# A change to a kernel

A Trainium2 kernel in raw Bass. Each change is traced through the code before it is run; then its result is given, and at the end why.

## The inputs

The reference program's inputs, by name, type and shape:

~~~text
L0_attn_x: float32 [8, 256, 256]
L0_attn_Wq: float32 [256, 256]
L0_attn_Wk: float32 [64, 256]
L0_attn_Wv: float32 [64, 256]
L0_attn_memory: float32 [64, 64]
L0_attn_memory_norm: float32 [64, 1]
L0_attn_memory_weight: float32 [1]
L0_ffn_gate_W_packed: int32 [2048, 128]
L0_ffn_gate_scales: float32 [2048, 8]
L0_ffn_up_W_packed: int32 [2048, 128]
L0_ffn_up_scales: float32 [2048, 8]
L0_ffn_down_W_packed: int32 [256, 1024]
L0_ffn_down_scales: float32 [256, 64]
L1_attn_Wq: float32 [256, 256]
L1_attn_Wk: float32 [256, 256]
L1_attn_Wv: float32 [256, 256]
L1_attn_Wo: float32 [256, 256]
L1_attn_conv_w: float32 [256, 1, 4]
L1_attn_conv_b: float32 [256]
L1_attn_ig_w: float32 [256, 256]
L1_attn_ig_b: float32 [256]
L1_attn_og_w: float32 [256, 256]
L1_attn_og_b: float32 [256]
L1_attn_gamma_w: float32 [16, 256]
L1_attn_gamma_b: float32 [16]
L1_attn_vn_g: float32 [16]
L1_attn_vn_b: float32 [16]
L1_attn_gn_g: float32 [256]
L1_attn_gn_b: float32 [256]
L1_attn_mn_g: float32 [16]
L1_attn_mn_b: float32 [16]
L1_ffn_w1: float32 [704, 256]
L1_ffn_w2: float32 [704, 256]
L1_ffn_w3: float32 [256, 704]
~~~

## The kernel

This version passes the check below. Parts that the changes do not touch are left out, as marked.

~~~python
from contextlib import ExitStack
import concourse.bass as bass
from concourse import mybir
ALU = mybir.AluOpType
ACT = mybir.ActivationFunctionType
AX_X = mybir.AxisListType.X
# ... lines 7 to 12 stand in the diff
KC = D // P
BATCH, SEQ = 8, 256
TOK = BATCH * SEQ
TILES = TOK // P
GROUPS = 4
GT = TOK // GROUPS
TPG = GT // P
BPG = BATCH // GROUPS
EPS = 1e-5
HEADS, QPK, DH = 8, 4, 8
DKV = HEADS * DH
SCALE = float(DH) ** -0.5
UNITS = BPG * HEADS
QKV = D + P + DKV
ROWS = 4 * 3 * DH
# ... lines 28 to 34 stand in the diff
def prime(nc, semaphores):
    with nc.Block() as block:
        @block.sync
        def _(sp):
            for s in semaphores:
                sp.sem_inc(s, START)
def layer0_attention(nc, stack, dram, keep):
    X, ident = keep["X"], keep["ident"]
    with ExitStack() as ctx:
        def sb(name, shape, dt=F32):
            return ctx.enter_context(nc.sbuf_tensor(name, shape, dt))
# ... lines 46 to 51 left out
        w_raw = sb("w_raw", [P, KC, QKV])
# ... lines 53 to 60 left out
        xn_hi = sb("xn_hi", [P, KC, GT], F32R)
        xn_lo = sb("xn_lo", [P, KC, GT], F32R)
        q_hi = sb("q_hi", [P, 2, GT], F32R)
        q_lo = sb("q_lo", [P, 2, GT], F32R)
# ... lines 65 to 70 stand in the diff
        K = sb("K", [P, HEADS, GT], F32R)
        V = sb("V", [P, TPG, HEADS, 32])
# ... lines 73 to 75 left out
        o_sb = sb("o_sb", [P, 2, 512])
        o_rec = sb("o_rec", [P, 16])
# ... lines 78 to 89 stand in the diff
        T4, NS = TPG, 4 * UNITS
        PAIRS = UNITS // 2
        @block.sync
        def _(sp):
            sp.dma_start(X[:], dram["x"].rearrange("(n p) d -> p n d", p=P)).then_inc(S["xloaded"], 16)
            sp.dma_start(const[:], dram["const"]).then_inc(S["loaded"], 16)
            sp.dma_start(w_raw[:], dram["wqkv"]).then_inc(S["loaded"], 16)
            sp.wait_ge(S["zeroed"], 1)
            for j in range(2):
# ... lines 99 to 105 stand in the diff
                sp.dma_start(keep["xall_lo"][:, :, bass.ds(at, GT)].bitcast(F32), xn_lo[:].bitcast(F32)).then_inc(S["xn_saved"], 16)
                for u in range(UNITS):
                    h, b = divmod(u, BPG)
                    row = ROWS + 2 * (h % 4)
                    sp.wait_ge(S["max_split"], START + i * UNITS + u + 1)
                    for part in range(2):
# ... lines 112 to 114 left out
                        ).then_inc(S["max_placed"], 16)
# ... lines 116 to 172 left out
        def _(dve):
# ... lines 174 to 181 left out
            dve.tensor_tensor(w_lo[:], w_raw[:], w_hi[:].bitcast(F32), ALU.subtract).then_inc(S["w_ready"], 1)
# ... lines 183 to 193 left out
            with dve.Fori(0, GROUPS) as i:
# ... lines 195 to 233 left out
                for t in range(TPG):
                    am = banks[6 + t % 2][:, 0:2 * 2 * (DKV + 1)].rearrange("p (q n) -> p q n", n=DKV + 1)
                    dve.wait_ge(S["mem_mm"], START + i * TPG + t + 1)
                    if t == 0:
                        dve.wait_ge(S["mem_done"], START + i * 3 * TPG)
                    else:
                        dve.wait_ge(S["mem_done"], START + i * 3 * TPG + 3 * t)
                    dve.reciprocal(a_rec[:], am[:, :, DKV]).then_inc(S["mem_done"], 1)
                    dve.wait_ge(S["mem_done"], START + i * 3 * TPG + 3 * t + 1)
                    dve.tensor_tensor(a_mem[:].rearrange("p (q n) -> p q n", n=DKV), am[:, :, 0:DKV],
                                      a_rec[:].rearrange("p (q n) -> p q n", n=1).to_broadcast([P, 4, DKV]),
                                      ALU.mult).then_inc(S["mem_done"], 1)
                    dve.wait_ge(S["mem_done"], START + i * 3 * TPG + 3 * t + 2)
# ... lines 247 to 252 stand in the diff
                        dve.wait_ge(S["max_placed"], START + i * 32 * UNITS + 32 * (u - 1))
                    else:
                        dve.wait_ge(S["max_placed"], START + i * 32 * UNITS)
                    if u >= 2:
                        dve.wait_ge(S["st_done"], START + i * NS + 4 * (u - 1))
                    dve.tensor_copy(max_parts[:, u % 2, 0, :], banks[6][0:8, 0:P]).then_inc(S["sem_w"], 1)
                    dve.wait_ge(S["sem_w"], TILES + i * UNITS + u + 1)
                    dve.tensor_tensor(max_parts[:, u % 2, 1, :], banks[6][0:8, 0:P], max_parts[:, u % 2, 0, :].bitcast(F32),
                                      ALU.subtract).then_inc(S["max_split"], 1)
                for slot in range(-2, UNITS + 2):
                    u = slot + 2
                    if u < UNITS:
                        for j in range(4):
                            dve.wait_ge(S["s_done"], START + i * NS + 4 * u + j + 1)
                            if j == 0 and u >= 2:
                                dve.wait_ge(S["max_turned"], START + i * UNITS + u - 1)
                            dve.tensor_reduce(neg_max[:, u % 2, 2 * j:2 * j + 2], banks[j % 2][:].rearrange("p (s n) -> p s n", s=2),
                                              AX_X, ALU.max, negate=True).then_inc(S["max_done"], 1)
                            if j == 1 and u >= 1:
# ... lines 272 to 277 stand in the diff
                        dve.wait_ge(S["o_turned"], START + i * PAIRS + pr + 1)
                        dve.wait_ge(S["o_normed"], START + i * 5 * PAIRS + 5 * pr)
                        dve.reciprocal(o_rec[:], banks[7][:].rearrange("p (g c) -> p g c", c=32)[:, :, DH]).then_inc(S["o_normed"], 1)
                        dve.wait_ge(S["o_normed"], START + i * 5 * PAIRS + 5 * pr + 1)
# ... lines 282 to 291 left out
                dve.scalar_tensor_tensor(out=xg, in0=att[:], scalar=mw[:, 3:4], in1=xg, op0=ALU.mult, op1=ALU.add).then_inc(S["x_updated"], 1)
# ... lines 293 to 412 left out
MLP = 2048
PAIRS_N = MLP // (2 * P)
WORDS = 3 * D
CHUNKS = MLP // P
def layer0_mlp(nc, dram, keep):
    X, ident, x_hi, x_lo = keep["X"], keep["ident"], keep["xall_hi"], keep["xall_lo"]
# ... lines 419 to 428 stand in the diff
        gelu = sb("gelu", [P, 2, GT])
        hid = sb("hid", [P, 2, GT])
        hid_hi = sb("hid_hi", [P, 2, GT], F32R)
        hid_lo = sb("hid_lo", [P, 2, GT], F32R)
# ... lines 433 to 443 stand in the diff
        def _(sp):
# ... lines 445 to 469 stand in the diff
        @block.gpsimd
        def _(pool):
            for a in range(PAIRS_N):
                pool.wait_ge(S["w_hi_done"], a + 1)
                pool.tensor_tensor(w_lo[:, a, :, :], w[:, a % 2, :, :], w_hi[:, a, :, :].bitcast(F32), ALU.subtract).then_inc(S["w_lo_done"], 1)
        @block.vector
        def _(dve):
            def turn(i, first):
                def hidden(c):
                    dve.wait_ge(S["gelu_done"], START + i * C + c + 1)
                    dve.wait_ge(S["up_done"], START + i * C + c + 1)
                    if c >= 2:
                        dve.wait_ge(S["hid_lo_done"], START + i * C + c - 1)
                    dve.tensor_tensor(hid[:, c % 2, :], gelu[:, c % 2, :], up_b[c % 2][:], ALU.mult).then_inc(S["hid_done"], 1)
# ... lines 484 to 497 left out
                    dve.tensor_tensor(xt, turn_b[t % 2][:, 0:D], xt, ALU.add).then_inc(S["x_updated"], 1)
# ... lines 499 to 576 left out
PAD = TAPS - 1
FFN, FFN_CHUNKS = 704, 6
C2_E, C2_CENTER, C2_COL = 0, P, 2 * P
N_CONST2 = 2 * P + 2
W_QK, W_V, W_IO, W_G, W_COLS = 0, 2 * D, 3 * D, 5 * D, 6 * D
G16, G256 = 4 * L1_DH, 2 * D
N_LOADS = 16
PAIR_HEADS = 2 * L1_HEADS
def layer1(nc, dram, keep, out):
    X, ident = keep["X"], keep["ident"]
    with ExitStack() as ctx:
        def sb(name, shape, dt=F32):
            return ctx.enter_context(nc.sbuf_tensor(name, shape, dt))
# ... lines 590 to 601 left out
        vn_g, vn_b, mn_g, mn_b = (par[:, L1_DH * n:L1_DH * n + L1_DH].rearrange("p (a d) -> p a d", a=1)
                                  .to_broadcast([P, PAIR_HEADS, L1_DH]) for n in range(4))
        gn_g, gn_b = par[:, G16:G16 + D], par[:, G16 + D:G16 + 2 * D]
        gn_g2, gn_b2 = (x.rearrange("p (a d) -> p a d", a=1).to_broadcast([P, BPG, D]) for x in (gn_g, gn_b))
# ... lines 606 to 616 left out
        with ExitStack() as prep:
            def tmp(name, shape, dt=F32):
                return prep.enter_context(nc.sbuf_tensor(name, shape, dt))
            w_raw = tmp("l1_raw", [P, KC, W_COLS])
# ... lines 621 to 632 left out
            def each(ap, n=L1_HEADS):
                return ap.rearrange("p (h a) -> p h a", a=1).to_broadcast([P, n, L1_DH])
# ... lines 635 to 667 left out
                pool.tensor_tensor(w_lo[:], w_raw[:], w_hi[:].bitcast(F32), ALU.subtract).then_inc(once["w_lo_done"], 1)
                pool.tensor_tensor(wo_lo[:], wo_raw[:], wo_hi[:].bitcast(F32), ALU.subtract).then_inc(once["w_lo_done"], 1)
# ... lines 670 to 678 left out
            def _(dve):
                for t in range(TILES):
                    dve.bn_stats(stats[:, t, :], X[:, t, :]).then_inc(once["stats_done"], 1)
                for t in range(TILES):
                    dve.wait_ge(once["stats_done"], t + 1)
                    ins = dve.bn_aggr(mv[:, t, :], stats[:, t, :])
# ... lines 685 to 717 left out
        xn_hi = sb("l1_xn_hi", [P, KC, GT], F32R)
        xn_lo = sb("l1_xn_lo", [P, KC, GT], F32R)
        xpad = sb("xpad", [P, KC, BPG, PAD + SEQ])
# ... lines 721 to 724 left out
        qk = sb("qk", [P, 2, TPG, D])
        sq = sb("sq", [P, BPG, 3, 2, D])
        ss = sb("ss", [P, BPG, 3 * PAIR_HEADS])
        rq = sb("rq", [P, BPG, PAIR_HEADS])
        q_kept = sb("q_kept", [P, TPG, D])
        vn = sb("vn", [P, TPG, D])
        gates = sb("gates", [P, 2, TPG, D])
# ... lines 732 to 743 left out
        hid = sb("l1_hid", [P, 2, GT])
        h_hi = sb("h_hi", [P, FFN_CHUNKS, GT], F32R)
# ... lines 746 to 761 stand in the diff
        block = ctx.enter_context(nc.Block())
        counted = dict.fromkeys(PER, 0)
        def inc(ins, name, by=1):
            counted[name] += by
            ins.then_inc(S[name], by)
        def pair(b):
            return slice(2 * b, 2 * b + 2)
        def flat(ap):
            return ap.rearrange("p a d -> p (a d)")
        def heads(ap):
            return ap.rearrange("p a (h d) -> p (a h) d", d=L1_DH)
        def turned(ap):
            return ap.rearrange("p (k n) -> p k n", k=KC)
        def each(ap):
            return ap.rearrange("p (h a) -> p h a", a=1).to_broadcast([P, PAIR_HEADS, L1_DH])
        def waiter(engine, g):
            def wait(name, k):
                engine.wait_ge(S[name], START + g * PER[name] + k)
            return wait
        def turns(engine, turn):
# ... lines 782 to 784 left out
            with engine.Fori(0, GROUPS - 1) as i:
                turn(i, i + 1)
# ... lines 787 to 792 stand in the diff
                at = sp.snap(i * GT)
                for b in range(BPG):
                    sp.wait_ge(S["res_done"], START + i * PER["res_done"] + b + 1)
                    inc(sp.dma_start(out[bass.ds(at + SEQ * b, SEQ), :].rearrange("(a p) d -> p a d", p=P), res[:, b, :, :]), f"stored{b}", 16)
            for n in range(2):
                sp.wait_ge(S[f"stored{n}"], START + 16 * GROUPS)
        @block.gpsimd
# ... lines 800 to 841 stand in the diff
                        wait("conv_sig", k + 1)
                        inc(pool.tensor_tensor(cs[:, k, :], cv[:, k, :], cs[:, k, :], ALU.mult), "xc_done")
# ... lines 844 to 879 stand in the diff
            act.wait_ge(pad_zeroed, 1)
            def turn(late, early):
                def xn_high(b):
                    wait = waiter(act, early)
                    wait("xn_turned", b + 1)
                    if b == 0:
# ... lines 886 to 892 stand in the diff
                def projected(t):
                    wait = waiter(act, early)
# ... lines 895 to 901 stand in the diff
                    wait = waiter(act, early)
# ... lines 903 to 911 stand in the diff
                    wait = waiter(act, early)
                    wait("hid_done", c + 1)
                    if c == 0:
                        wait("down_done", 0)
                    inc(act.activation(h_hi[:, c, :], hid[:, c % 2, :], ACT.Copy), "h_hi_done")
# ... lines 917 to 925 left out
                def decays(m):
                    wait = waiter(act, early)
                    wait("gamma_done", m + 1)
                    if m == 0:
                        wait("scan_done", 0)
                    inc(act.activation(decay[:, m, :], banks[m][:], ACT.Sigmoid, bias=gamma_b[:, m:m + 1]), "decay_done")
# ... lines 932 to 938 stand in the diff
                def gate(t):
# ... lines 940 to 947 stand in the diff
                    wait("mem_centered", b + 1)
                    inc(act.activation(osq[:, b, :], banks[4 + b][:], ACT.Square), "mem_sq")
                def output_squared(b):
                    wait = waiter(act, late)
                    wait("cen_done", b + 1)
                    inc(act.activation(osq[:, b, :], flat(o[:, pair(b), :]), ACT.Square), "cen_sq")
                def output_high(b):
                    wait = waiter(act, late)
                    wait("o_turned", b + 1)
# ... lines 957 to 967 left out
                if early is not None:
# ... lines 969 to 974 left out
                    hidden(2)
                    convolved()
# ... lines 977 to 987 stand in the diff
                    gate(1)
# ... lines 989 to 999 left out
        def _(dve):
            def turn(late, early):
                links = [0, 0]
                def link(ins, g, which):
                    links[which] += 1
                    inc(ins, ("roots", "roots_late")[which])
                    waiter(dve, g)(("roots", "roots_late")[which], links[which])
                def inverse_root(x, g, which, done):
# ... lines 1008 to 1010 left out
                    for step in range(3):
                        link(dve.tensor_tensor(t, x, y, ALU.mult), g, which)
                        link(dve.scalar_tensor_tensor(out=t, in0=t, scalar=-0.5, in1=y, op0=ALU.mult, op1=ALU.mult), g, which)
                        ins = dve.scalar_tensor_tensor(out=x if step == 2 else y, in0=t, scalar=1.5, in1=y, op0=ALU.add, op1=ALU.mult)
# ... lines 1015 to 1018 left out
                def normalise():
                    wait = waiter(dve, early)
                    wait("xn_turned", 0)
                    for t in range(TPG):
                        at = early * TPG + t
                        one = slice(at, at + 1) if isinstance(early, int) else bass.ds(at, 1)
                        x = flat(X[:, one, :]).rearrange("p (j k) -> p k j", k=KC)
                        inc(dve.tensor_scalar(xn[:, t, :, :], x, mv[:, one, 0], rstd[:, one], ALU.subtract, ALU.mult), "xn_ready")
                def convolve():
# ... lines 1028 to 1031 left out
                    for tap in range(TAPS):
                        for k in range(KC):
                            src = xpad[:, k, :, tap:tap + SEQ]
                            dst = cv[:, k, :].rearrange("p (b s) -> p b s", b=BPG)
                            if tap == 0:
                                ins = dve.tensor_scalar(dst, src, conv[:, k, 0:1], conv[:, k, TAPS:TAPS + 1], ALU.mult, ALU.add)
                            else:
                                wait("conv_step", n - 1)
                                ins = dve.scalar_tensor_tensor(out=dst, in0=src, scalar=conv[:, k, tap:tap + 1], in1=dst, op0=ALU.mult, op1=ALU.add)
                            inc(ins, "conv_step")
# ... lines 1042 to 1048 stand in the diff
                        wait("v_sq", b + 1)
                        inc(dve.tensor_reduce(ss[:, b, :], sq[:, b, :, :, :].rearrange("p c a (h d) -> p (c a h) d", d=L1_DH), AX_X, ALU.add), "ss_summed")
# ... lines 1051 to 1057 left out
                    for b in range(BPG):
                        inc(dve.tensor_tensor(heads(vn[:, pair(b), :]), heads(turned(banks[b][:])), each(ss[:, b, 2 * PAIR_HEADS:]), ALU.mult), "vn_done")
                def hidden(c):
# ... lines 1061 to 1072 stand in the diff
                    at = early * TPG + 2 * b
                    x = X[:, slice(at, at + 2) if isinstance(early, int) else bass.ds(at, 2), :]
                    inc(dve.tensor_tensor(x, x, turned(banks[6 + b][:]), ALU.add), "mlp_done")
                def scan(b):
                    wait = waiter(dve, late)
                    wait("b_turned", b + 1)
                    wait("decay_done", KC)
                    wait("mem_centered", 0)
                    for m in range(KC):
                        ins = dve.tensor_tensor_scan(mem[:, m, SEQ * b:SEQ * b + SEQ], decay[:, m, SEQ * b:SEQ * b + SEQ],
                                                     banks[4 + b][:, SEQ * m:SEQ * m + SEQ], 0.0, ALU.mult, ALU.add)
                    inc(ins, "scan_done")
                def memory_normed():
# ... lines 1086 to 1093 left out
                    wait("o_turned", 0)
                    for b in range(BPG):
# ... lines 1096 to 1102 stand in the diff
                                                 op0=ALU.mult, op1=ALU.add), "cen_done")
                def output_normed():
                    wait = waiter(dve, late)
                    for b in range(BPG):
                        wait("cen_sq", b + 1)
                        inc(dve.tensor_reduce(s2[:, b, :], osq[:, b, :].rearrange("p (h d) -> p h d", d=L1_DH), AX_X, ALU.add), "s2_done")
                    wait("s2_done", BPG)
                    wait("q_kept", 1)
# ... lines 1111 to 1114 left out
                    inc(dve.tensor_tensor(s2[:], s2[:], rq[:], ALU.mult), "ro_done")
                    wait("ro_done", 1)
                    for b in range(BPG):
                        inc(dve.tensor_tensor(heads(o[:, pair(b), :]), heads(o[:, pair(b), :]), each(s2[:, b, :]), ALU.mult), "on_done")
# ... lines 1119 to 1122 left out
                def residual(b):
# ... lines 1124 to 1126 left out
                    at = late * TPG + 2 * b
# ... lines 1128 to 1134 left out
                    memory_normed()
                if early is not None:
# ... lines 1137 to 1157 stand in the diff
                    output_low(1)
                    residual(1)
# ... lines 1160 to 1164 left out
        def _(pe):
# ... lines 1166 to 1176 left out
            def turn(late, early):
                def xn_turn(b):
                    wait = waiter(pe, early)
                    wait("xn_ready", 2 * b + 2)
                    wait("decay_done", 0)
                    for t in range(2 * b, 2 * b + 2):
                        for k in range(KC):
                            mm = pe.transpose(banks[b][:, SEQ * k + P * (t % 2):SEQ * k + P * (t % 2) + P], xn[:, t, k, :], ident[:])
                    inc(mm, "xn_turned")
# ... lines 1186 to 1192 stand in the diff
                        wait("gates_done", 0)
                    inc(product(banks[2 + t % 2][:], rows(xn_hi, xn_lo, t), cols(W_QK, W_V)), "qk_done")
                def value(b):
                    wait = waiter(pe, early)
                    wait("xpad_done", b + 1)
                    for t in range(2 * b, 2 * b + 2):
                        mm = product(banks[b][:, D * (t % 2):D * (t % 2) + D], rows(xn_hi, xn_lo, t), cols(W_V, W_IO))
                    inc(mm, "v_done")
                def ffn_up(c):
# ... lines 1202 to 1208 stand in the diff
                    for bank, w in ((6, w1), (7, w2)):
                        n = 0
                        for x in (xn_hi, xn_lo):
                            for k in range(KC):
                                mm = pe.matmul(banks[bank][:], w[:, k, P * c:P * c + P], x[:, k, :], start=(n == 0), stop=(n == 3))
                                n += 1
                    inc(mm, "up_done")
# ... lines 1216 to 1223 stand in the diff
                        for n, h in enumerate((h_hi, h_lo)):
                            for c in range(FFN_CHUNKS):
                                mm = pe.matmul(dst, h[:, c, P * t:P * t + P], w3[:, c, :], start=(n == 0 and c == 0), stop=(n == 1 and c == FFN_CHUNKS - 1))
                    inc(mm, "down_done")
                def gamma(m):
                    wait = waiter(pe, early)
                    wait("xc_lo_done", KC)
                    wait("vn_done", m + 1)
                    inc(product(banks[m][:], cols(W_G + P * m, W_G + P * m + P), [lambda k, x=x: x[:, k, :] for x in (xc_hi, xc_lo)]), "gamma_done")
                def gate(t):
# ... lines 1234 to 1237 left out
                    else:
                        wait("gates_done", t - 1)
                    bank = banks[2 + t % 2][:]
                    product(bank, rows(xc_hi, xc_lo, t), cols(W_IO, W_G), last=False)
# ... lines 1242 to 1248 stand in the diff
                            mm = pe.transpose(banks[4 + b][:, SEQ * m + P * (t % 2):SEQ * m + P * (t % 2) + P], vn[:, t, P * m:P * m + P], ident[:])
                    inc(mm, "b_turned")
                def center_rows(b):
# ... lines 1252 to 1255 left out
                            mm = pe.matmul(banks[4 + b][:, D * (t % 2) + P * m:D * (t % 2) + P * m + P], mem[:, m, P * t:P * t + P], center, start=True, stop=True)
# ... lines 1257 to 1263 stand in the diff
                    inc(mm, "o_turned")
# ... lines 1265 to 1285 left out
                if early is not None:
# ... lines 1287 to 1289 left out
                    ffn_up(1)
                    query_key(3)
# ... lines 1292 to 1299 stand in the diff
                    gate(1)
# ... lines 1301 to 1317 left out
def build(nc, dram, out):
    with ExitStack() as stack:
        def sb(name, shape, dt=F32):
            return stack.enter_context(nc.sbuf_tensor(name, shape, dt))
        keep = {
# ... lines 1323 to 1327 left out
        with nc.Block() as block:
            @block.vector
            def _(dve):
                dve.memset(keep["eps"][:], EPS).then_inc(start, 1)
# ... lines 1332 to 1337 stand in the diff
        layer1(nc, dram, keep, out)
# ... lines 1339 to 1397 left out
def kernel(**inputs):
# ... lines 1399 to 1402 left out
    arrays, dram = {}, {}
    for name, a in layouts(inputs, np).items():
        a = np.ascontiguousarray(a)
        arrays[f"in_{name}"] = a
        dram[name] = nc.dram_tensor(f"in_{name}", a.shape, mybir.dt.from_np(a.dtype), kind="ExternalInput").ap()
# ... lines 1408 to 1411 left out
~~~

## The check

Each version is built for the chip and then run in the instruction-level simulator with its race detector on. The run must end, and the outputs must be finite and agree with the reference within bounds. A version can fail by a data race, a semaphore race, a deadlock, NaN or inf, wrong values, a read of memory that it has not written, or a refusal by the build. The simulator fills memory that was never written with NaN and refuses most reads of bytes that still belong to an earlier tile.

## Change 1, to the kernel above

~~~diff
--- before.py
+++ after.py
@@ -7,6 +7,7 @@
 F32 = mybir.dt.float32
 F32R = mybir.dt.float32r
 I32 = mybir.dt.int32
+U16 = mybir.dt.uint16
 F8 = mybir.dt.float8e4
 P = 128
 D = 256
@@ -28,7 +29,7 @@
 C_ID, C_SELQ, C_SELK, C_COL = 0, P, P + 8 * P, P + 16 * P
 NCONST = C_COL + 6
 START = 1
-IN_LOOPS_0 = """k_b_done k_parts_done max_done max_placed max_split max_turned mem_done mem_mm o_normed o_turned
+IN_LOOPS_0 = """codes_loaded decoded k_b_done k_parts_done max_done max_placed max_split max_turned mem_done mem_mm o_normed o_turned
     probs_done proj pv_copied pv_done q_exp_done q_lo_done s_done sel_act sel_dve selected sigma_done
     st_done v_done x_updated xn_hi_done xn_lo_done xn_ready xn_saved xn_turned""".split()
 IN_LOOPS_1 = """down_step gate_done gelu_done hid_done hid_hi_done hid_lo_done up_done x_updated y_done y_turned""".split()
@@ -65,6 +66,7 @@
         q_tanh = sb("q_tanh", [P, 2, GT])
         q_rec = sb("q_rec", [P, 2, GT])
         sigma = sb("sigma", [P, 2, GT])
+        codes = [w_raw[:].rearrange("p k n -> p (k n)")[:, 0:WORDS].bitcast(I32), sb("codes", [P, WORDS], I32)[:]]
         k_b = sb("k_b", [P, GT], F32R)
         k_parts = sb("k_parts", [P, GT], F32R)
         Q = sb("Q", [P, 2, BPG, QPK, SEQ], F32R)
@@ -78,12 +80,13 @@
         att = sb("att", [P, TPG, D])
         a_rec = sb("a_rec", [P, 4])
         a_mem = sb("a_mem", [P, D])
+        code_part = sb("code_part", [P, WORDS], I32)
         banks = [ctx.enter_context(nc.psum_tensor(f"bank{n}", [P, 512], F32)) for n in range(8)]
         names = """loaded xloaded const_ready zeroed sem_w w_hi_done w_ready mv_ready std_ready rstd_ready mw_exp mw_ready
             xn_ready xn_turned xn_hi_done xn_lo_done xn_saved
             proj q_exp_done q_hi_done q_lo_done k_b_done k_parts_done v_done sigma_done
             selected sel_act sel_dve mem_mm mem_done s_done max_done max_turned max_split max_placed
-            st_done probs_done pv_done pv_copied o_turned o_normed x_updated""".split()
+            st_done probs_done pv_done pv_copied o_turned o_normed x_updated codes_loaded decoded""".split()
         S = {n: sem(f"a_{n}") for n in names}
         prime(nc, [S[n] for n in IN_LOOPS_0])
         block = ctx.enter_context(nc.Block())
@@ -99,7 +102,11 @@
                 sp.dma_start(mem2[64 * j:64 * j + 64, j, 0:DKV], dram["memory"]).then_inc(S["loaded"], 16)
                 sp.dma_start(mem2[64 * j:64 * j + 64, j, DKV:DKV + 1], dram["memory_norm"]).then_inc(S["loaded"], 16)
             sp.dma_start(mw[:, 0:1], dram["memory_weight"].rearrange("(a b) -> a b", a=1).partition_broadcast(P)).then_inc(S["loaded"], 16)
+            sp.wait_ge(S["w_ready"], 1)
             with sp.Fori(0, GROUPS) as i:
+                sp.wait_ge(S["decoded"], START + i * 10)
+                for n in range(2):
+                    sp.dma_start(codes[n], dram["codes"][:, bass.ds(i * 2 + n, 1), :].rearrange("p a n -> p (a n)")).then_inc(S["codes_loaded"], 16)
                 at = sp.snap(i * GT)
                 sp.wait_ge(S["xn_lo_done"], START + i * T4 + T4)
                 sp.dma_start(keep["xall_hi"][:, :, bass.ds(at, GT)].bitcast(F32), xn_hi[:].bitcast(F32)).then_inc(S["xn_saved"], 16)
@@ -247,6 +254,19 @@
                     xt = X[:, bass.ds(i * TPG + t, 1), :].rearrange("p a d -> p (a d)")
                     dve.scalar_tensor_tensor(out=xt, in0=a_mem[:], scalar=mw[:, 2:3], in1=xt,
                                              op0=ALU.mult, op1=ALU.add).then_inc(S["mem_done"], 1)
+                def decode(n):
+                    c, part = codes[n], code_part[:]
+                    done = START + i * 10 + 5 * n
+                    dve.wait_ge(S["codes_loaded"], START + i * 32 + 32)
+                    dve.tensor_scalar(part, c, 4, 0xF00, ALU.logical_shift_left, ALU.bitwise_and).then_inc(S["decoded"], 1)
+                    dve.wait_ge(S["decoded"], done + 1)
+                    dve.scalar_tensor_tensor(out=c, in0=c, scalar=0xF, in1=part, op0=ALU.bitwise_and, op1=ALU.bitwise_or).then_inc(S["decoded"], 1)
+                    dve.wait_ge(S["decoded"], done + 2)
+                    dve.tensor_scalar(part, c, 0x808, 4, ALU.bitwise_and, ALU.logical_shift_left).then_inc(S["decoded"], 1)
+                    dve.tensor_scalar(c, c, 0x707, 2, ALU.bitwise_and, ALU.logical_shift_left).then_inc(S["decoded"], 1)
+                    dve.wait_ge(S["decoded"], done + 4)
+                    out = keep["code_bytes"][:, bass.ds(i * 2 + n, 1), :].rearrange("p a n -> p (a n)")
+                    dve.tensor_tensor(out, c, part, ALU.bitwise_or).then_inc(S["decoded"], 1)
                 def turned_max(u):
                     dve.wait_ge(S["max_turned"], START + i * UNITS + u + 1)
                     if u >= 2:
@@ -272,6 +292,9 @@
                                 turned_max(u - 1)
                     elif u == UNITS:
                         turned_max(UNITS - 1)
+                        decode(0)
+                    elif u == UNITS + 2:
+                        decode(1)
                     if slot >= 3 and slot % 2 == 1:
                         pr = (slot - 3) // 2
                         ot = banks[7][:].rearrange("p (l s g c) -> p l s g c", l=2, s=2, g=4)
@@ -419,10 +442,8 @@
     with ExitStack() as ctx:
         def sb(name, shape, dt=F32):
             return ctx.enter_context(nc.sbuf_tensor(name, shape, dt))
-        codes = sb("codes", [P, 2, WORDS], I32)
+        code_bytes = keep["code_bytes"]
         scales = sb("scales", [P, 2, WORDS])
-        bits_a = sb("bits_a", [P, WORDS], I32)
-        bits_b = sb("bits_b", [P, WORDS], I32)
         w = sb("w", [P, 2, 2, WORDS])
         w_hi = sb("w2_hi", [P, PAIRS_N, 2, WORDS], F32R)
         w_lo = sb("w2_lo", [P, PAIRS_N, 2, WORDS], F32R)
@@ -433,11 +454,11 @@
         y = sb("y", [P, KC, GT])
         banks = [ctx.enter_context(nc.psum_tensor(f"mbank{n}", [P, 512], F32)) for n in range(8)]
         gate_b, up_b, down_b, turn_b = banks[0:2], banks[2:4], banks[4:6], banks[6:8]
-        names = """code_even code_odd decoded w_done w_hi_done w_lo_done gate_done up_done gelu_done hid_done
+        names = """scales_even scales_odd w_done w_hi_done w_lo_done gate_done up_done gelu_done hid_done
             hid_hi_done hid_lo_done down_step y_done y_turned x_updated""".split()
         S = {n: ctx.enter_context(nc.semaphore(f"m_{n}")) for n in names}
         prime(nc, [S[n] for n in IN_LOOPS_1])
-        code_sem = [S["code_even"], S["code_odd"]]
+        scale_sem = [S["scales_even"], S["scales_odd"]]
         block = ctx.enter_context(nc.Block())
         C = CHUNKS
         @block.sync
@@ -445,25 +466,13 @@
             for a in range(PAIRS_N):
                 if a >= 2:
                     sp.wait_ge(S["w_done"], a - 1)
-                sp.dma_start(codes[:, a % 2, :], dram["codes"][:, a, :]).then_inc(code_sem[a % 2], 16)
-                sp.dma_start(scales[:, a % 2, :], dram["scales"][:, a, :]).then_inc(code_sem[a % 2], 16)
+                sp.dma_start(scales[:, a % 2, :], dram["scales"][:, a, :]).then_inc(scale_sem[a % 2], 16)
         def decode(dve, a):
-            c, s = codes[:, a % 2, :], scales[:, a % 2, :]
-            n = 5 * a
-            dve.wait_ge(code_sem[a % 2], 32 * (a // 2 + 1))
-            dve.tensor_scalar(bits_a[:], c, 4, 0xF00, ALU.logical_shift_left, ALU.bitwise_and).then_inc(S["decoded"], 1)
-            dve.wait_ge(S["decoded"], n + 1)
-            dve.scalar_tensor_tensor(out=bits_b[:], in0=c, scalar=0xF, in1=bits_a[:],
-                                     op0=ALU.bitwise_and, op1=ALU.bitwise_or).then_inc(S["decoded"], 1)
-            dve.wait_ge(S["decoded"], n + 2)
-            dve.tensor_scalar(bits_a[:], bits_b[:], 0x808, 4, ALU.bitwise_and, ALU.logical_shift_left).then_inc(S["decoded"], 1)
-            dve.tensor_scalar(bits_b[:], bits_b[:], 0x707, 2, ALU.bitwise_and, ALU.logical_shift_left).then_inc(S["decoded"], 1)
-            dve.wait_ge(S["decoded"], n + 4)
-            dve.tensor_tensor(bits_b[:], bits_b[:], bits_a[:], ALU.bitwise_or).then_inc(S["decoded"], 1)
-            dve.wait_ge(S["decoded"], n + 5)
+            s = scales[:, a % 2, :]
+            dve.wait_ge(scale_sem[a % 2], 16 * (a // 2 + 1))
             if a >= 2:
                 dve.wait_ge(S["w_lo_done"], a - 1)
-            values = bits_b[:].bitcast(F8).rearrange("p (n b) -> p b n", b=4)
+            values = code_bytes[:, a, :].bitcast(F8).rearrange("p (n b) -> p b n", b=2)
             dve.scalar_tensor_tensor(out=w[:, a % 2, 0, :], in0=values[:, 0, :], scalar=64.0, in1=s, op0=ALU.mult, op1=ALU.mult)
             dve.scalar_tensor_tensor(out=w[:, a % 2, 1, :], in0=values[:, 1, :], scalar=64.0, in1=s,
                                      op0=ALU.mult, op1=ALU.mult).then_inc(S["w_done"], 1)
@@ -746,16 +755,16 @@
         h_lo = sb("h_lo", [P, FFN_CHUNKS, GT], F32R)
         res = sb("res", [P, BPG, 2, D])
         banks = [ctx.enter_context(nc.psum_tensor(f"lbank{n}", [P, 512], F32)) for n in range(8)]
-        PER = dict(xn_ready=TPG, xn_turned=BPG, xn_hi_done=BPG, xpad_done=BPG, xn_lo_done=BPG,
+        PER = dict(xn_ready=TPG, xn_turned=BPG, xn_hi_done=BPG, xpad_done=BPG, xn_lo_done0=1, xn_lo_done1=1,
                    conv_step=8, conv_sig=KC, xc_done=KC, xc_hi_done=KC, xc_lo_done=KC,
                    qk_done=TPG, v_done=BPG, qk_copied=TPG, qk_sq=TPG, v_sq=BPG, ss_summed=BPG, norm_done=1, q_kept=1,
-                   vn_done=BPG, gamma_done=KC, decay_done=KC, io_done=TPG, gates_done=TPG, kv_done=BPG, b_done=BPG,
+                   vn_done=BPG, gamma_done=KC, decay_done=KC, io_done=TPG, gates_done=TPG, kv_link0=3, kv_link1=3, kv_done0=1, kv_done1=1, b_done0=1, b_done1=1,
                    up_done=FFN_CHUNKS, sig_done=FFN_CHUNKS, hid_done=FFN_CHUNKS, h_hi_done=FFN_CHUNKS,
-                   h_lo_done=FFN_CHUNKS // 2, h_lo_odd=FFN_CHUNKS // 2, down_done=BPG, mlp_done=BPG,
+                   **{f"h_lo_done{c}": 1 for c in range(FFN_CHUNKS)}, down_done=BPG, mlp_done=BPG,
                    b_turned=BPG, scan_done=BPG, mem_centered=BPG, mem_sq=BPG, sm_done=BPG, rm_done=1, mn_done=BPG,
-                   op_done=BPG, so_done=BPG, cen_done=BPG, cen_sq=BPG, s2_done=BPG, ro_done=1, on_done=BPG, o_done=BPG,
+                   op_link0=2, op_link1=2, op_done0=1, op_done1=1, so_done=BPG, cen_done=BPG, cen_sq=BPG, s2_done=BPG, ro_done=1, on_done=BPG, o_link0=2, o_link1=2, o_done0=1, o_done1=1,
                    o_turned=BPG, o_hi_done=BPG, o_lo_done=BPG, y_done=BPG, res_done=BPG,
-                   stored0=16, stored1=16, chain=BPG * 3, chain_late=BPG * 4, roots=10, roots_late=23)
+                   stored0=16, stored1=16, roots=10, roots_late=23)
         S = {n: ctx.enter_context(nc.semaphore(f"l_{n}")) for n in PER}
         prime(nc, list(S.values()))
         pad_zeroed = ctx.enter_context(nc.semaphore("pad_zeroed"))
@@ -787,6 +796,57 @@
             whole = dict(counted)
             turn(GROUPS - 1, None)
             counted.update(whole)
+        def linked(engine, wait, name, steps):
+            for n, step in enumerate(steps):
+                if n:
+                    wait(name, n)
+                ins = engine.tensor_tensor(*step)
+                if n + 1 < len(steps):
+                    inc(ins, name)
+            return ins
+        def xn_low(engine, early, b):
+            wait = waiter(engine, early)
+            wait("xpad_done", b + 1)
+            wait("v_done", 0)
+            wait("up_done", 0)
+            at = slice(SEQ * b, SEQ * b + SEQ)
+            inc(engine.tensor_tensor(xn_lo[:, :, at], xpad[:, :, b, PAD:PAD + SEQ], xn_hi[:, :, at].bitcast(F32), ALU.subtract), f"xn_lo_done{b}")
+        def hidden_low(engine, early, c):
+            wait = waiter(engine, early)
+            wait("h_hi_done", c + 1)
+            inc(engine.tensor_tensor(h_lo[:, c, :], hid[:, c % 2, :], h_hi[:, c, :].bitcast(F32), ALU.subtract), f"h_lo_done{c}")
+        def values(engine, early, b):
+            wait = waiter(engine, early)
+            wait("vn_done", b + 1)
+            wait("qk_copied", 2 * b + 2)
+            v, k = vn[:, pair(b), :], qk[:, 1, pair(b), :]
+            inc(linked(engine, wait, f"kv_link{b}", [
+                (heads(v), heads(v), vn_g, ALU.mult),
+                (heads(v), heads(v), vn_b, ALU.add),
+                (heads(k), heads(k), each(ss[:, b, PAIR_HEADS:2 * PAIR_HEADS]), ALU.mult),
+                (k, k, v, ALU.mult)]), f"kv_done{b}")
+        def through_input_gate(engine, early, b):
+            wait = waiter(engine, early)
+            wait("gates_done", 2 * b + 2)
+            wait(f"kv_done{b}", 1)
+            inc(engine.tensor_tensor(vn[:, pair(b), :], qk[:, 1, pair(b), :], gates[:, 0, pair(b), :], ALU.mult), f"b_done{b}")
+        def memory_scaled(engine, late, b):
+            wait = waiter(engine, late)
+            wait("mn_done", b + 1)
+            wait("q_kept", 1)
+            y = o[:, pair(b), :]
+            inc(linked(engine, wait, f"op_link{b}", [
+                (heads(y), heads(y), mn_g, ALU.mult),
+                (heads(y), heads(y), mn_b, ALU.add),
+                (y, y, q_kept[:, pair(b), :], ALU.mult)]), f"op_done{b}")
+        def gated(engine, late, b):
+            wait = waiter(engine, late)
+            wait("on_done", b + 1)
+            y = o[:, pair(b), :]
+            inc(linked(engine, wait, f"o_link{b}", [
+                (y, y, gn_g2, ALU.mult),
+                (y, y, gn_b2, ALU.add),
+                (y, y, gates[:, 1, pair(b), :], ALU.mult)]), f"o_done{b}")
         @block.sync
         def _(sp):
             with sp.Fori(0, GROUPS) as i:
@@ -800,42 +860,6 @@
         def _(pool):
             pool.memset(xpad[:], 0.0).then_inc(pad_zeroed, 1)
             def turn(late, early):
-                links = [0, 0]
-                def link(ins, g, which):
-                    links[which] += 1
-                    inc(ins, ("chain", "chain_late")[which])
-                    waiter(pool, g)(("chain", "chain_late")[which], links[which])
-                def xn_low(b):
-                    wait = waiter(pool, early)
-                    wait("xpad_done", b + 1)
-                    wait("v_done", 0)
-                    wait("up_done", 0)
-                    at = slice(SEQ * b, SEQ * b + SEQ)
-                    inc(pool.tensor_tensor(xn_lo[:, :, at], xpad[:, :, b, PAD:PAD + SEQ], xn_hi[:, :, at].bitcast(F32), ALU.subtract), "xn_lo_done")
-                def memory_scaled(b):
-                    wait = waiter(pool, late)
-                    wait("mn_done", b + 1)
-                    y = o[:, pair(b), :]
-                    link(pool.tensor_tensor(heads(y), heads(y), mn_g, ALU.mult), late, 1)
-                    link(pool.tensor_tensor(heads(y), heads(y), mn_b, ALU.add), late, 1)
-                    wait("q_kept", 1)
-                    inc(pool.tensor_tensor(y, y, q_kept[:, pair(b), :], ALU.mult), "op_done")
-                def values(b):
-                    wait = waiter(pool, early)
-                    wait("vn_done", b + 1)
-                    wait("qk_copied", 2 * b + 2)
-                    v, k = vn[:, pair(b), :], qk[:, 1, pair(b), :]
-                    link(pool.tensor_tensor(heads(v), heads(v), vn_g, ALU.mult), early, 0)
-                    link(pool.tensor_tensor(heads(v), heads(v), vn_b, ALU.add), early, 0)
-                    link(pool.tensor_tensor(heads(k), heads(k), each(ss[:, b, PAIR_HEADS:2 * PAIR_HEADS]), ALU.mult), early, 0)
-                    inc(pool.tensor_tensor(k, k, v, ALU.mult), "kv_done")
-                def gated(b):
-                    wait = waiter(pool, late)
-                    wait("on_done", b + 1)
-                    y = o[:, pair(b), :]
-                    link(pool.tensor_tensor(y, y, gn_g2, ALU.mult), late, 1)
-                    link(pool.tensor_tensor(y, y, gn_b2, ALU.add), late, 1)
-                    inc(pool.tensor_tensor(y, y, gates[:, 1, pair(b), :], ALU.mult), "o_done")
                 def convolved():
                     wait = waiter(pool, early)
                     for k in range(KC):
@@ -844,36 +868,26 @@
                     for k in range(KC):
                         wait("xc_hi_done", k + 1)
                         inc(pool.tensor_tensor(xc_lo[:, k, :], cs[:, k, :], xc_hi[:, k, :].bitcast(F32), ALU.subtract), "xc_lo_done")
-                def hidden_low(c):
-                    wait = waiter(pool, early)
-                    wait("h_hi_done", c + 1)
-                    inc(pool.tensor_tensor(h_lo[:, c, :], hid[:, c % 2, :], h_hi[:, c, :].bitcast(F32), ALU.subtract), "h_lo_odd")
-                def through_input_gate(b):
-                    wait = waiter(pool, early)
-                    wait("gates_done", 2 * b + 2)
-                    wait("kv_done", b + 1)
-                    inc(pool.tensor_tensor(vn[:, pair(b), :], qk[:, 1, pair(b), :], gates[:, 0, pair(b), :], ALU.mult), "b_done")
-                if early is not None:
-                    xn_low(0)
-                    xn_low(1)
-                if late is not None:
-                    memory_scaled(0)
-                    memory_scaled(1)
-                if early is not None:
-                    hidden_low(1)
+                if early is not None:
+                    xn_low(pool, early, 0)
+                    xn_low(pool, early, 1)
+                if late is not None:
+                    memory_scaled(pool, late, 0)
+                    memory_scaled(pool, late, 1)
+                if early is not None:
+                    hidden_low(pool, early, 1)
                     convolved()
-                    values(0)
-                if late is not None:
-                    gated(0)
-                if early is not None:
-                    hidden_low(3)
-                    values(1)
-                if late is not None:
-                    gated(1)
-                if early is not None:
-                    hidden_low(5)
-                    through_input_gate(0)
-                    through_input_gate(1)
+                    hidden_low(pool, early, 2)
+                    values(pool, early, 0)
+                    values(pool, early, 1)
+                    hidden_low(pool, early, 3)
+                if late is not None:
+                    gated(pool, late, 0)
+                if early is not None:
+                    hidden_low(pool, early, 4)
+                    hidden_low(pool, early, 5)
+                    through_input_gate(pool, early, 0)
+                    through_input_gate(pool, early, 1)
             turns(pool, turn)
         @block.scalar
         def _(act):
@@ -886,7 +900,8 @@
                         wait("v_done", 0)
                         wait("up_done", 0)
                         wait("conv_step", 0)
-                        wait("xn_lo_done", 0)
+                        wait("xn_lo_done0", 0)
+                        wait("xn_lo_done1", 0)
                     src = turned(banks[b][:])
                     inc(act.activation(xn_hi[:, :, SEQ * b:SEQ * b + SEQ], src, ACT.Copy), "xn_hi_done")
                     inc(act.activation(xpad[:, :, b, PAD:PAD + SEQ], src, ACT.Copy), "xpad_done")
@@ -895,7 +910,8 @@
                     wait("qk_done", t + 1)
                     if t == 0:
                         wait("ss_summed", 0)
-                        wait("b_done", 0)
+                        wait("b_done0", 0)
+                        wait("b_done1", 0)
                     inc(act.activation(qk[:, :, t, :], turned(banks[2 + t % 2][:]), ACT.Copy), "qk_copied")
                     inc(act.activation(sq[:, t // 2, 0:2, t % 2, :], turned(banks[2 + t % 2][:]), ACT.Square), "qk_sq")
                 def values_squared(b):
@@ -903,9 +919,11 @@
                     wait("v_done", b + 1)
                     inc(act.activation(sq[:, b, 2, :, :], turned(banks[b][:]), ACT.Square), "v_sq")
                 def hidden(c):
-                    wait = waiter(act, early)
                     if c > 0:
                         hidden_high(c - 1)
+                    sigmoid(c)
+                def sigmoid(c):
+                    wait = waiter(act, early)
                     wait("up_done", c + 1)
                     inc(act.activation(sig[:, c % 2, :], banks[6][:], ACT.Sigmoid), "sig_done")
                 def hidden_high(c):
@@ -932,7 +950,8 @@
                 def queries_kept():
                     wait = waiter(act, early)
                     wait("norm_done", 1)
-                    wait("op_done", 0)
+                    wait("op_done0", 0)
+                    wait("op_done1", 0)
                     wait("ro_done", 0)
                     act.activation(q_kept[:], qk[:, 0, :, :], ACT.Copy)
                     inc(act.activation(rq[:], ss[:, :, 0:PAIR_HEADS], ACT.Copy), "q_kept")
@@ -940,8 +959,10 @@
                     wait = waiter(act, early)
                     wait("io_done", t + 1)
                     if t == 0:
-                        wait("o_done", 0)
-                        wait("b_done", 0)
+                        wait("o_done0", 0)
+                        wait("o_done1", 0)
+                        wait("b_done0", 0)
+                        wait("b_done1", 0)
                     inc(act.activation(gates[:, :, t, :], turned(banks[2 + t % 2][:]), ACT.Sigmoid), "gates_done")
                 def memory_squared(b):
                     wait = waiter(act, late)
@@ -977,11 +998,14 @@
                     hidden(3)
                 if late is not None:
                     output_squared(0)
+                if early is not None:
+                    hidden_high(3)
+                if late is not None:
                     output_squared(1)
                 if early is not None:
                     decays(0)
-                    hidden(4)
                     decays(1)
+                    sigmoid(4)
                     hidden(5)
                     hidden_high(5)
                     gate(0)
@@ -1042,7 +1066,8 @@
                             n += 1
                 def norms():
                     wait = waiter(dve, early)
-                    wait("kv_done", 0)
+                    wait("kv_done0", 0)
+                    wait("kv_done1", 0)
                     wait("q_kept", 0)
                     for b in range(BPG):
                         wait("qk_sq", 2 * b + 2)
@@ -1061,12 +1086,8 @@
                     wait = waiter(dve, early)
                     wait("sig_done", c + 1)
                     if c >= 2:
-                        wait("h_lo_odd" if c % 2 else "h_lo_done", c // 2)
+                        wait(f"h_lo_done{c - 2}", 1)
                     inc(dve.tensor_tensor(hid[:, c % 2, :], sig[:, c % 2, :], banks[7][:], ALU.mult), "hid_done")
-                def hidden_low(c):
-                    wait = waiter(dve, early)
-                    wait("h_hi_done", c + 1)
-                    inc(dve.tensor_tensor(h_lo[:, c, :], hid[:, c % 2, :], h_hi[:, c, :].bitcast(F32), ALU.subtract), "h_lo_done")
                 def mlp_added(b):
                     wait = waiter(dve, early)
                     wait("down_done", b + 1)
@@ -1096,7 +1117,7 @@
                         inc(dve.tensor_tensor(heads(o[:, pair(b), :]), heads(turned(banks[4 + b][:])), each(sm[:, b, :]), ALU.mult), "mn_done")
                 def output_centered(b):
                     wait = waiter(dve, late)
-                    wait("op_done", b + 1)
+                    wait(f"op_done{b}", 1)
                     inc(dve.tensor_reduce(so[:, b, :], heads(o[:, pair(b), :]), AX_X, ALU.add), "so_done")
                     wait("so_done", b + 1)
                     inc(dve.scalar_tensor_tensor(out=heads(o[:, pair(b), :]), in0=each(so[:, b, :]), scalar=-1.0 / L1_DH, in1=heads(o[:, pair(b), :]),
@@ -1137,21 +1158,22 @@
                     hidden(0)
                     convolve()
                     hidden(1)
-                    hidden_low(0)
+                    hidden_low(dve, early, 0)
+                    hidden(2)
+                if late is not None:
+                    output_centered(0)
+                if early is not None:
+                    hidden(3)
+                if late is not None:
+                    output_centered(1)
+                if early is not None:
                     norms()
                 if late is not None:
-                    output_centered(0)
-                    output_centered(1)
-                if early is not None:
-                    hidden(2)
-                    hidden(3)
-                    hidden_low(2)
-                if late is not None:
                     output_normed()
+                    gated(dve, late, 1)
                 if early is not None:
                     hidden(4)
                     hidden(5)
-                    hidden_low(4)
                 if late is not None:
                     output_low(0)
                     residual(0)
@@ -1186,7 +1208,7 @@
                 def query_key(t):
                     wait = waiter(pe, early)
                     wait("xn_hi_done", t // 2 + 1)
-                    wait("xn_lo_done", t // 2 + 1)
+                    wait(f"xn_lo_done{t // 2}", 1)
                     if t >= 2:
                         wait("qk_sq", t - 1)
                     else:
@@ -1202,7 +1224,8 @@
                     wait = waiter(pe, early)
                     if c == 0:
                         wait("xn_hi_done", BPG)
-                        wait("xn_lo_done", BPG)
+                        wait("xn_lo_done0", 1)
+                        wait("xn_lo_done1", 1)
                         wait("mlp_done", 0)
                     else:
                         wait("hid_done", c)
@@ -1216,8 +1239,8 @@
                 def ffn_down(b):
                     wait = waiter(pe, early)
                     if b == 0:
-                        wait("h_lo_done", FFN_CHUNKS // 2)
-                        wait("h_lo_odd", FFN_CHUNKS // 2)
+                        for c in range(FFN_CHUNKS):
+                            wait(f"h_lo_done{c}", 1)
                         wait("hid_done", FFN_CHUNKS)
                     for t in range(2 * b, 2 * b + 2):
                         dst = banks[6 + b][:, D * (t % 2):D * (t % 2) + D]
@@ -1242,7 +1265,7 @@
                     inc(pe.matmul(bank, ones_rows[:], bias[:], start=False, stop=True), "io_done")
                 def b_turn(b):
                     wait = waiter(pe, late)
-                    wait("b_done", b + 1)
+                    wait(f"b_done{b}", 1)
                     wait("res_done", 0)
                     for t in range(2 * b, 2 * b + 2):
                         for m in range(KC):
@@ -1257,7 +1280,7 @@
                     inc(mm, "mem_centered")
                 def o_turn(b):
                     wait = waiter(pe, late)
-                    wait("o_done", b + 1)
+                    wait(f"o_done{b}", 1)
                     for t in range(2 * b, 2 * b + 2):
                         for m in range(KC):
                             mm = pe.transpose(banks[4 + b][:, SEQ * m + P * (t % 2):SEQ * m + P * (t % 2) + P], o[:, t, P * m:P * m + P], ident[:])
@@ -1292,8 +1315,8 @@
                     value(1)
                     ffn_up(2)
                     ffn_up(3)
+                    ffn_up(4)
                     gamma(0)
-                    ffn_up(4)
                     gamma(1)
                     ffn_up(5)
                     gate(0)
@@ -1332,6 +1355,7 @@
         with (
             nc.sbuf_tensor("xall_hi", [P, KC, TOK], F32R) as keep["xall_hi"],
             nc.sbuf_tensor("xall_lo", [P, KC, TOK], F32R) as keep["xall_lo"],
+            nc.sbuf_tensor("code_bytes", [P, PAIRS_N, WORDS], U16) as keep["code_bytes"],
         ):
             layer0_attention(nc, stack, dram, keep)
             layer0_mlp(nc, dram, keep)
~~~

### Trace

1. Hunks in order.
- U16 is added.
- codes_loaded and decoded join IN_LOOPS_0 and the layer-0 names.
- codes[0] is a view of w_raw; codes[1] and code_part are new [P, WORDS] I32 buffers.
- sp waits w_ready, then loads two code planes per group.
- dve gets decode(n), called at u == UNITS and u == UNITS + 2.
- The MLP drops codes, bits_a and bits_b, keeps scales with scale_sem, and reads keep["code_bytes"].
- Layer 1's PER splits xn_lo_done, kv_done, b_done, h_lo_done, op_done and o_done, and adds kv_link, op_link and o_link.
- Helpers move out of the pool, and pool, act, dve and pe are reordered.
- build allocates code_bytes.

2. Shapes. QKV = 256+128+64 = 448, so w_raw holds 2*448 = 896 words and [0:768] fits. PAIRS_N = 8, and `i * 2 + n` covers 0..7. code_bytes is 8*768 U16; a plane bitcast to F8 gives 1536 bytes, and "(n b)" with b=2 gives [P, 2, 768], matching s. The old code used bytes 0 and 1 of each 4-byte word, now the only two kept. WORDS is a module global defined before any call.

3. Does the final or survive the U16 output? After `c & 0xF | (c << 4) & 0xF00`, the masks 0x808 and 0x707 give at most 0x8080 | 0x1C1C = 0x9C9C, which fits 16 bits. The Trainium skill, on DVE scalar operands and raw-bit mode, says bitwise ops pass raw bits and a uint16 stream gets the low 16 bits. It names no rule on mixing I32 inputs with a U16 output, so a builder refusal stays a small unknown.

4. Is w_raw still wanted when codes[0] lands? The subtract carries `.then_inc(S["w_ready"], 1)` and reads w_raw and w_hi; w_hi is needed first. sp waits w_ready 1 before the loop. All loads dve needs are issued before that wait, so no cycle forms. Other users of w_raw or w_ready would be in left-out lines.

5. Counts in decode. Both semaphores start at 1. Group 0: sp waits decoded 1, and two DMAs take codes_loaded to 33; decode(0) waits 1+32, the full sum, so partial arrivals cannot pass. It increments to 2, 3, 4, 5, 6 with waits at 2, 3 and 5. decode(1): done = 6, waits 7, 8, 10, ending at 11. Group 1: sp waits 11. Group 3: sp waits 31, dve ends at 41. A reload therefore follows the last read of c.

6. Inside decode, the third op writes part after the second, which read part, completed (wait done+2). `tensor_scalar(c, c, 0x707...)` overwrites c behind a read of c on the same engine, and only this write-after-read is left unwaited. decode(1)'s first write of part comes behind decode(0)'s last read with slot 15's waited `o_normed` increment between. Every read-after-write has its wait.

7. Could sp's new wait stall group i? decode(1) of group i-1 is at u = 18, slot 16, within the range -2..17. sp's previous-group work (max_placed up to u = 15) precedes it, and dve needs nothing from sp's group i there. No cycle.

8. MLP. One DMA per slot gives 16*(a//2+1); a = 0 waits 16, a = 6 waits 64. The reload of scales waits w_done a-1, carried by the second of two in-order readers. code_bytes is complete when the earlier block ends.

9. Space. The MLP swaps 6144+3072+3072 = 12288 bytes for 12288. The attention stage gains 3072+3072+12288 = 18432, beside unlisted buffers; its total cannot be formed from the printed lines.

10. `linked` counts. Four steps give 3 increments (kv_link 3), three give 2 (op_link, o_link 2). Step n waits n, so each step sees its predecessor complete, on Pool as on dve.

11. Steady turn, deadlock.
- dve hidden(2) needs sigmoid(2) and its own h_lo_done0; hidden_low(0) needs hidden_high(0), inside act's hidden(1).
- hidden(3) needs h_lo_done1: pool does it before convolved, after hidden_high(1) in act's hidden(2).
- act's hidden(3) needs up_done 4, and ffn_up(3) needs hid_done 3: done.
- output_centered(0), (1) need pool's memory_scaled, early in its queue.
- act output_squared(0), hidden_high(3) and output_squared(1) need cen_done 1, hid_done 4 and cen_done 2: all before norms on dve.
- PE ffn_up(4) needs hid_done 4, then gamma needs vn_done from norms and pool's xc_lo.
- dve output_normed needs both cen_sq; gated(dve, 1) waits on_done 2.
- act decays, then sigmoid(4); hidden(4) needs h_lo_done2, which pool does after convolved.
- hidden(5) needs sigmoid(5) and h_lo_done3; pool reaches that after values, which need vn_done.
- pool's gated(0) needs on_done 1, already issued ahead on dve. The chain moves.

12. Could queries_kept sit ahead of hidden(2) in unseen act lines, now that norms is later? It waits `ro_done` 0 of early, the late group's ro_done, which the old dve queue gave only after hidden(3); hidden(3) needs act's later sigmoid. The passing version excludes that place, so it comes after the printed span.

13. hid reuse across groups: hidden(0) has no h_lo wait, and pool now does hidden_low(4). hidden(0) waits sig_done, hence up_done, hence ffn_up(0)'s `wait("mlp_done", 0)`; the earlier group's mlp_added followed down_done, and ffn_down waits all six h_lo_done. Ordered.

14. gates reuse: dve now reads gates[:, 1] for pair 1. Act's gate(0) waits o_done0 and o_done1 at 0 for early, so both readers of late are finished. qk reuse waits b_done0 and b_done1; ss reuse waits kv_done0 and kv_done1; xpad reuse waits both xn_lo_done. sig[0], rewritten by sigmoid(4), is behind up_done 5, hence hid_done 4.

15. End turns. With late None, the early parts keep the same order. With early None, act squares 0 then 1, dve centres 0, 1, normalises and gates 1, pool gates 0. No wait on an absent early item shows. PER has about 72 semaphores, below the 256 on the core, of which some are reserved.

16. Weighing. No printed line yields a race, cycle or wrong count. The riskiest new access is the DMA into w_raw through codes[0], closed by `sp.wait_ge(S["w_ready"], 1)`. Residual doubt is attention-stage space and the I32-to-U16 or. The forecast is a pass.

Verdict before the run: it passes the check (chance of passing: 80 in 100).

### Result

The version was refused by the build.

~~~text
AssertionError: tensor_tensor: the bit-vector op bitwise_or needs in0, in1 and out of the same dtype (or, for a shift of a 64-bit in0, a uint32 in1), got in0 dt.int32, in1 dt.int32 and out dt.uint16 (neuron-cc: its ISA check s3s3d3_tt_src_dst_dtype fails with "inst failed assertion check")
  line 1360, in build: layer0_attention(nc, stack, dram, keep)
  line 179, in layer0_attention: @block.vector
  line 295, in _: decode(0)
  line 269, in decode: dve.tensor_tensor(out, c, part, ALU.bitwise_or).then_inc(S["decoded"], 1)
~~~

## Trying a fix

The build refuses the last line of decode(0): a tensor_tensor with bitwise_or must have in0, in1 and out of one dtype. Here c and part are int32, from codes and code_part, while the change made code_bytes U16, so out is uint16. Step 3 bounded the result at 0x9C9C but left this mixing of dtypes open. The four earlier operations of decode stay in I32 and passed. The repair can supply uint16 inputs holding the low half of each word. A bitcast to U16 gives 2*WORDS elements; grouping them in twos and taking the first gives WORDS elements, bytes 0 and 1 of each word. Viewing the inputs keeps the compact U16 output and all five increments. A wider output would double code_bytes, and a separate copy would change the counts. decode(1) uses the same line.

~~~diff
--- before.py
+++ after.py
@@ -267,5 +267,6 @@
                     dve.wait_ge(S["decoded"], done + 4)
                     out = keep["code_bytes"][:, bass.ds(i * 2 + n, 1), :].rearrange("p a n -> p (a n)")
-                    dve.tensor_tensor(out, c, part, ALU.bitwise_or).then_inc(S["decoded"], 1)
+                    low_c, low_part = (x.bitcast(U16).rearrange("p (n b) -> p b n", b=2)[:, 0, :] for x in (c, part))
+                    dve.tensor_tensor(out, low_c, low_part, ALU.bitwise_or).then_inc(S["decoded"], 1)
                 def turned_max(u):
                     dve.wait_ge(S["max_turned"], START + i * UNITS + u + 1)
~~~

All three operands are now uint16 with shape [P, WORDS], so the dtype rule is met. The low halves hold every result bit, the MLP reads the same two bytes, and no count or buffer changes. The remaining risks are the bitcast of the sliced w_raw view, the attention stage's space total, and a fault in the reordered layer 1 that the refusal hid. The printed waits show none, so a pass is expected. Chance of passing: 82 in 100.

The patched version passed the check.

The run confirms that equal uint16 dtypes satisfy the build and that the low halves carry the right bytes; the patched version was not run on a chip. The patch cures the fault for the check. It adds no wait and gives up no part of the change: `code_bytes` stays U16 and `decode` keeps its five increments. The reordered layer 1 and the attention stage's space passed as part of the whole version.

## Why change 1 failed

The deciding rule comes from the message: a bitwise `tensor_tensor` is judged by the dtypes of its operands, whatever values they hold. It is applied while the instruction is built, at `decode(0)`, so no semaphore value or loop trip plays a part. Before the change the last operation of `decode` wrote `bits_b`, an I32 buffer, from I32 inputs, and the bitcast came afterwards; equal dtypes protected it.

On a chip. The build refuses this version, so no program exists and nothing reaches a chip.

The trace in hindsight. Step 3 stood at the right instruction and left it open as "a builder refusal stays a small unknown". It took "a uint16 stream gets the low 16 bits" as support for narrowing an int32 result. The skill's sentence tells which bits a uint16 stream reads and writes, while the refusal turns on which dtypes one instruction may combine, so the doubt deserved more weight. Step 16 kept it only as residual doubt, and its forecast of a pass was false.

The printed code showed the contrast: the removed `decode` kept all five operations in I32, and in the new one only the last line changes width. Step 3's arithmetic, ending at 0x9C9C, was right, but it settled the value and not the operands' legality. It is also what makes the low half of each word enough for the patched version.

Step 12 holds: had `queries_kept` stood before `hidden(2)`, the kernel before the change, which passed, would have deadlocked on `ro_done`. The patched version passes with the order of the change kept, so no fault lay there.

To carry over. When a change alters the dtype of any operand of a bit-vector `tensor_tensor`, compare the dtypes of both inputs and the output before the values: the build requires them equal, save that a shift of a 64-bit in0 may take a uint32 in1. For an and, or or xor of int32 inputs whose result fits 16 bits, a uint16 view of the inputs' low halves makes the dtypes equal and keeps the bits.
